# A change to a kernel

A Trainium2 kernel in raw Bass. Each change is traced through the code before it is run; then its result is given, and at the end why.

## The inputs

From the reference program:

~~~python
kernel_name = 'mk_prb_d2_jaxref_r4_2d0a06'
~~~

The reference program's inputs, by name, type and shape:

~~~text
L0_attn_seq_embeddings: float32 [8, 1024, 256]
L0_attn_in_proj_w: float32 [1024, 256]
L0_attn_conv_w: float32 [512, 1, 4]
L0_attn_conv_b: float32 [512]
L0_attn_x_proj_w: float32 [96, 512]
L0_attn_dt_proj_w: float32 [512, 64]
L0_attn_dt_proj_b: float32 [512]
L0_attn_A_log: float32 [512, 16]
L0_attn_D: float32 [512]
L0_attn_out_proj_w: float32 [256, 512]
L0_attn_ffn_w1: float32 [1024, 256]
L0_attn_ffn_b1: float32 [1024]
L0_attn_ffn_w2: float32 [256, 1024]
L0_attn_ffn_b2: float32 [256]
L0_ffn_scores: float32 [1024, 8]
L0_ffn_expert_weights: float32 [1024, 2]
L0_ffn_top_experts: int32 [1024, 2]
L0_ffn_w1: float32 [256, 2048]
L0_ffn_w2: float32 [2048, 256]
L1_attn_qkv_w: float32 [256, 768]
L1_attn_qkv_b: float32 [768]
L1_attn_w1_write: float32 [256, 64]
L1_attn_w2_write: float32 [256, 64]
L1_attn_w1_read: float32 [256, 64]
L1_attn_w2_read: float32 [256, 64]
L1_attn_memv_w: float32 [256, 256]
L1_attn_memv_b: float32 [256]
L1_attn_memg_w: float32 [256, 16]
L1_attn_memg_b: float32 [16]
L1_attn_mem_scale: float32 [16]
L1_attn_out_w: float32 [256, 256]
L1_attn_out_b: float32 [256]
L1_attn_J: float32 [6, 6]
L1_attn_decays: float32 [16]
L1_ffn_W1: float32 [1024, 256]
L1_ffn_b1: float32 [1024]
L1_ffn_W2: float32 [256, 1024]
L1_ffn_b2: float32 [256]
L1_ffn_scale: float32 []
~~~

## The kernel

This version passes the check below. Parts that the changes do not touch are left out, as marked.

~~~python
from contextlib import ExitStack
import concourse.bass as bass
from concourse import mybir
F32 = mybir.dt.float32
F32R = mybir.dt.float32r
BF16 = mybir.dt.bfloat16
ALU = mybir.AluOpType
ACT = mybir.ActivationFunctionType
AX_X = mybir.AxisListType.X
P = 128
B, S, D = 8, 1024, 256
NT = S // P
KD = D // P
HALF = 512
NC = S // HALF
TC = HALF // P
DI, NS, DTR, NCONV = 512, 16, 64, 4
MI = DI // P
FF = 1024
MF = FF // P
ME = 2048 // P
# ... lines 22 to 28 stand in the diff
EPS = 1e-5
LN_UNITS = [("xt", c, k) for c in range(NC) for k in range(KD)]
WEIGHTS = [("in", KD * 2 * DI), ("xproj", MI * (DTR + 2 * NS)), ("dt", DI), ("oproj", MI * D), ("qk", KD * 2 * D), ("ta", KD * 464), ("tb", KD * 320), ("out", KD * D),
# ... lines 32 to 37 left out
    at, out = 0, {}
# ... lines 39 to 45 left out
def ring_plan(units):
    plan, owner, count = {}, {}, {"a": 0, "v": 0}
    for n, (name, banks, drainers) in enumerate(units):
        need = {"a": 0, "v": 0}
        for bank in banks:
            for who, k in owner.get(bank, {}).items():
                need[who] = max(need[who], k)
        for who in drainers:
            count[who] += 1
        for bank in banks:
            owner[bank] = {who: count[who] for who in drainers}
        assert name not in plan
        plan[name] = (banks, n + 1, need, dict(owner[banks[0]]))
# ... lines 59 to 80 left out
MD = MI // ND
# ... lines 82 to 88 left out
W_SLOTS = 6
# ... lines 90 to 133 left out
    at, out = 0.0, []
    for i in range(NH + 2):
        at = max(at, float(i * STEPS))
# ... lines 137 to 144 left out
def put(table, at, task, end=NH * STEPS):
# ... lines 146 to 209 left out
def layer1_names():
    out = [(("1",) + u, "a") for u in LN_UNITS]
    for t in range(NT):
        out += [(("pa", t), "av"), (("pb", t), "av")]
    out += [(("lt", c), "a") for c in range(NC)]
    out += [(("jw", c), "a") for c in range(NC)]
# ... lines 216 to 224 stand in the diff
    return [(jt, ch) for ch in range(NC) for jt in range(TC * (ch + 1))]
def max_width(it, ch):
    return min(HALF, (it + 1) * P - ch * HALF)
def exp_width(jt, ch):
    return min(HALF, (ch + 1) * HALF - jt * P)
def attention_events():
    sm = [("sm", g, it, ch) for g in range(NG) for it, ch in max_chunks()]
    st = [("st", g, jt, ch) for g in range(NG) for jt, ch in exp_chunks()]
    per_max, per_exp = len(max_chunks()), len(exp_chunks())
    ev, turn = [], []
    def maxima(i):
        if i < len(sm):
            ev.append(sm[i])
        if 0 < i - ROWS_LAG < len(sm) and (i - ROWS_LAG + 1) % per_max == 0:
# ... lines 239 to 256 stand in the diff
    for _, _, jt, ch in EXPS:
# ... lines 258 to 270 stand in the diff
EXPS = [e for e in EVENTS if e[0] == "st"]
RING_COLS = 4 * S
# ... lines 273 to 284 stand in the diff
    out = [(("zt", k, c), "a") for c in range(NC) for k in range(KD)]
    out += [(("e1", k, c), "v") for k in range(KD) for c in range(NC)]
    out += [(("e2", q), "v") for q in range(MF // 2)]
    for c in range(NC):
        out += [(("g", c, m), "a") for m in range(MF)]
# ... lines 290 to 297 stand in the diff
        def sb(name, shape, dt=F32, where=ctx):
            return where.enter_context(nc.sbuf_tensor(name, shape, dt))
        def sem(name):
            return ctx.enter_context(nc.semaphore(name))
# ... lines 302 to 305 left out
        def place(at, *buffers):
            views = []
            for name, shape, *dt in buffers:
                views.append(nc.alloc_sbuf_tensor_at(name, shape, dt[0] if dt else F32, offset=at))
                n = 4
                for extent in shape[1:]:
                    n *= extent
                at += -(-n // 32) * 32
            assert at <= arena_end, (at, arena_end)
            return views + [at]
        def param(name):
            a, b = P_AT[name]
            return p_all[:, a:b]
        ident = param("ident")
# ... lines 320 to 334 left out
        xm1, delta1, du1, h0, _ = place(
            par1_at, ("xm1", [P, MI, HALF]), ("delta1", [P, MI, HALF]), ("du1", [P, MI, HALF]), ("h0", [P, MF, HALF]))
        yT, _ = place(raw_at, ("yT", [P, MI, HALF]))
        moe2, moe_h, _ = place(par1_at, ("moe2", [P, ME, D]), ("moe_h", [P, 3, HALF]))
        moe1, _ = place(par1_at + 3 * MI * HALF * 4, ("moe1", [P, KD, ME * P]))
# ... lines 340 to 343 left out
        (w_l1, x_row, xn1, xT, ident_b, mask_b, out_bias, ln1_stats, ln1_mv, ln1_rstd, l1_at) = place(
            arena_at, ("w_l1", [P, W_COLS - L0_COLS]), ("x_row", [P, NT, D]), ("xn1", [P, NT, D]),
            ("xT", [P, KD, S + 1]), ("ident_b", [P, P], BF16), ("mask_b", [P, 2, P], BF16), ("out_bias", [P, D]),
            ("ln1_stats", [P, NT, 6]), ("ln1_mv", [P, NT, 2]), ("ln1_rstd", [P, NT]))
        assert arena_at + 4 * (W_COLS - L0_COLS) <= after_scan
        def weight(name, k=None):
# ... lines 350 to 383 stand in the diff
            return ps[:, tt // 2, (tt % 2) * D:(tt % 2 + 1) * D]
        def state_bank(k):
            return ps[:, DECAY_BANKS[k % len(DECAY_BANKS)], :]
# ... lines 387 to 391 left out
        weights1_in = sem("weights1_in")
# ... lines 393 to 445 left out
        drained_a = sem("drained_a")
        drained_v = sem("drained_v")
# ... lines 448 to 455 left out
        rows_in = sem("rows_in")
# ... lines 457 to 459 left out
        lines_sqrt = sem("lines_sqrt")
        lines_done = sem("lines_done")
        feat_w_done = sem("feat_w_done")
        feat_r_done = sem("feat_r_done")
# ... lines 464 to 490 stand in the diff
                nc.tensor.wait_ge(drained_a, need["a"])
            if need["v"]:
                nc.tensor.wait_ge(drained_v, need["v"])
            return ps[:, banks[0]:banks[-1] + 1, :].rearrange("p b n -> p (b n)")
        def full(eng, plan, unit):
            banks, ready, _, _ = plan[unit]
            eng.wait_ge(ring_filled, ready)
            return ps[:, banks[0]:banks[-1] + 1, :].rearrange("p b n -> p (b n)")
        def drained(eng, plan, unit, who):
            eng.wait_ge(drained_a if who == "a" else drained_v, plan[unit][3][who])
        chain = {"v": 0, "a": 0, "p": 0}
        def link(who, ins):
            chain[who] += 1
            signal = {"v": chain_v, "a": chain_a, "p": chain_p}[who]
            ins.then_inc(signal, 1)
            {"v": nc.vector, "a": nc.scalar, "p": nc.gpsimd}[who].wait_ge(signal, chain[who])
# ... lines 507 to 519 left out
        def tokens(t, n=P, shift=1):
            return slice(shift + t * P, shift + t * P + n)
# ... lines 522 to 533 left out
        def _(sp):
# ... lines 535 to 578 left out
            sp.dma_start(w_l1[:, :], w_in[:, L0_COLS:W_COLS]).then_inc(weights1_in, 16)
            for task in SP_AT[NH * GROUPS]:
                row_task(task)
# ... lines 582 to 587 stand in the diff
                    sp.wait_ge(xn_done, NT)
                sp.wait_ge(l1_clear, 1)
                for r in range(8):
                    sp.dma_start(even[r:r + 1, (r % 4) * D:(r % 4 + 1) * D], xn1[1 + 2 * r:2 + 2 * r, 0, :])\
# ... lines 592 to 639 stand in the diff
                                 done[:, i, :, :]).then_inc(out_left, 16)
                sp.wait_ge(out_left, 16 * (NT // 2))
                end_round(sp, b + 2, leader=True)
        @block.tensor
        def _(pe):
            mm, tp = nc.tensor.matmul, nc.tensor.transpose
            def mlp_down(plan, unit, tag_hidden, down, first, last_one):
                drained(pe, plan, unit, "a")
# ... lines 648 to 651 left out
            def side(unit):
                kind, j = unit[0], unit[1]
                bank = claim(L0_PLAN, unit)
                half = slice((j % NC) * HALF, (j % NC + 1) * HALF)
# ... lines 656 to 747 left out
            def add_y(j, e, u, d):
                slot = piece_of(j, e, u, d) % W_SLOTS
                for t in range(TC):
                    last = mm(acc_tile(t)[:, d * P:(d + 1) * P], heavy[:, slot, t * P:(t + 1) * P], ident,
                              is_transpose=True, start=(u == 0 and d == 0 and t % 2 == 0), stop=(u == NS),
                              skip_group_check=True)
# ... lines 754 to 769 left out
            def attention():
                plan = ROW_PLAN
# ... lines 772 to 788 stand in the diff
                                      start=False, stop=True, skip_group_check=True)
                        last.then_inc(ring_filled, 1)
                    elif kind == "mt":
# ... lines 792 to 842 stand in the diff
                plan = ROW_PLAN
                for unit in LN_UNITS:
                    _, c, k = unit
# ... lines 846 to 852 left out
                for t in range(NT):
# ... lines 854 to 860 left out
                    for k in range(KD):
                        mm(bank[:, 0:D], xT[:, k, tokens(t)], tb[:, k, 0:D], start=(k == 0), stop=(k == KD - 1),
                           skip_group_check=True)
# ... lines 864 to 881 left out
                pe.wait_ge(feat_r_done, 1)
                pe.wait_ge(feat_w_done, 1)
                for ch in range(FCH):
                    for c in range(NC):
                        for name, feat in (("fw", feat_w), ("fr", feat_r)):
                            bank = claim(plan, (name, ch, c))
                            for tt in range(TC):
# ... lines 889 to 904 stand in the diff
                for t in range(NT):
                    for ch in range(FCH):
# ... lines 907 to 913 stand in the diff
                        bank = claim(plan, ("zt", k, c))
                        pe.wait_ge(z_done, 1)
# ... lines 916 to 918 left out
                pe.wait_ge(rows_in, 160)
# ... lines 920 to 961 left out
        def _(act):
            def f(out_, in_, func, **kw):
                return nc.scalar.activation(out_, in_, func, **kw)
# ... lines 965 to 1092 left out
            def keep_xT(plan, prefix):
                for unit in LN_UNITS:
                    _, c, k = unit
                    bank = full(act, plan, prefix + unit)
                    f(xT[:, k, tokens(TC * c, HALF)], bank, ACT.Copy).then_inc(drained_a, 1)
            def hidden(plan, tag, c, n_hidden, func, bias, dst, base):
                for m in range(n_hidden):
                    bank = full(act, plan, (tag, c, m))
                    if base + m >= 3:
                        act.wait_ge(h_read, base + m - 2)
                    kw = {"bias": bias[:, m:m + 1]} if bias is not None else {}
# ... lines 1104 to 1133 stand in the diff
                for t in range(NT):
                    bank = full(act, plan, ("pa", t))
                    f(pt1[:, t, 64:128], bank[:, D:D + 64], ACT.Copy).then_inc(tap_done, 1)
                    f(pt2[:, t, :], bank[:, D + 64:D + 192], ACT.Copy).then_inc(drained_a, 1)
                    bank = full(act, plan, ("pb", t))
                    f(pt1[:, t, 0:64], bank[:, D:D + 64], ACT.Copy).then_inc(drained_a, 1)
                act.wait_ge(lines_sq, 1)
                f(norm[:, :], norm[:, :], ACT.Sqrt).then_inc(lines_sqrt, 1)
                for c in range(NC):
                    bank = full(act, plan, ("lt", c))
                    f(linesT[:, c * HALF:(c + 1) * HALF], bank[0:6 * H, :], ACT.Copy).then_inc(drained_a, 1)
                for c in range(NC):
# ... lines 1146 to 1163 stand in the diff
                        bank = full(act, plan, ("zt", k, c))
                        f(zT[:, k, c * HALF:(c + 1) * HALF], bank, ACT.Copy).then_inc(drained_a, 1)
                if b + 1 < B:
# ... lines 1167 to 1173 left out
        def _(dve):
# ... lines 1175 to 1253 left out
            for c in range(NC):
                dve.wait_ge(h_read, ME * (c + 1))
                for tt in range(TC):
                    t = TC * c + tt
                    ins = V.scalar_tensor_tensor(mix[:, t, :], acc_tile(tt), ew_sum[:, t:t + 1], mix[:, t, :],
# ... lines 1259 to 1299 left out
            def normalise(n):
# ... lines 1301 to 1309 left out
                for t in range(NT):
                    V.tensor_scalar(xn1[:, t, :], xn1[:, t, :], ln1_mv[:, t, 0:1], ln1_rstd[:, t:t + 1], ALU.subtract,
                                    ALU.mult).then_inc(xn_done, 1)
            def line_coordinates(t):
                dve.wait_ge(outer_done, t + 1)
                o = outer[:, t % 2]
                at = 0
                for i in range(3):
                    last = V.tensor_tensor(lines[:, t, :, at:at + 3 - i], o[:, :, i, i + 1:4], o[:, :, i + 1:4, i],
# ... lines 1319 to 1340 stand in the diff
                    drained(dve, plan, ("pb", t), "a")
                    V.tensor_tensor(z[:, t, :], bank[:, 0:D], param("mvb"), ALU.add).then_inc(drained_v, 1)
                    if t >= 1:
# ... lines 1344 to 1361 left out
                for ch in range(FCH):
                    for c in range(NC):
                        bank = full(dve, plan, ("fw", ch, c))
                        g = gsum[:, ch % 2]
                        V.tensor_tensor_scan(g[:, 1 + c * HALF:1 + (c + 1) * HALF],
                                             rate.broadcast_to([FR, HALF]), bank[0:FR, :],
                                             g[:, HALF:HALF + 1] if c else 0.0, ALU.mult, ALU.add)\
                            .then_inc(drained_v, 1)
                        drained(dve, plan, ("fw", ch, c), "v")
# ... lines 1371 to 1377 stand in the diff
                dve.wait_ge(sig_done, 2)
                link("v", V.tensor_tensor(mem_in[:, :, :], mem_in[:, :, :], gate_in[:, :, :], ALU.mult))
                link("v", V.tensor_reduce(gate8[:, :], mem_in[:, :, :], AX_X, ALU.add))
                link("v", V.tensor_scalar(gate8[:, :], gate8[:, :], 1.0 / H, None, ALU.mult))
                for t in range(NT):
                    last = V.tensor_scalar(z[:, t, :], z[:, t, :], gate8[:, t:t + 1], None, ALU.mult)
                last.then_inc(gates_read, 1)
# ... lines 1385 to 1391 stand in the diff
                        g, it, ch = e[1:]
# ... lines 1393 to 1426 stand in the diff
                        link("v", V.reciprocal(rden[:, :, :], bank[:, :, :, DH]))
                        V.tensor_tensor(seq[:, :, :, :], bank[:, :, :, 0:DH],
                                        rden[:, :, :].unsqueeze(3).broadcast_to([P, NT, 2, DH]), ALU.mult)\
                            .then_inc(drained_v, 1)
                        drained(dve, plan, e, "v")
                        part = z[:, :, g * 2 * DH:(g + 1) * 2 * DH]
                        last = V.tensor_tensor(part, part, seq[:, :, :, :].rearrange("p t h d -> p t (h d)"), ALU.add)
                last.then_inc(z_done, 1)
# ... lines 1435 to 1441 stand in the diff
                for k in range(KD):
                    for c in range(NC):
                        bank = full(dve, plan, ("e1", k, c))
                        half = slice(c * HALF, (c + 1) * HALF)
                        V.scalar_tensor_tensor(g1[:, k, half], bank, scale, w1[:, k, half], ALU.mult, ALU.add)\
                            .then_inc(drained_v, 1)
                for q in range(MF // 2):
                    bank = full(dve, plan, ("e2", q))
                    V.scalar_tensor_tensor(g2[:, 2 * q:2 * q + 2, :], bank.rearrange("p (k n) -> p k n", k=2), scale,
                                           w2[:, 2 * q:2 * q + 2, :], ALU.mult, ALU.add).then_inc(drained_v, 1)
# ... lines 1452 to 1471 left out
        def _(pool):
# ... lines 1473 to 1490 left out
            for g in range(NH * GROUPS):
# ... lines 1492 to 1498 left out
                G.tensor_tensor(drive[:, g % DRIVE_SLOTS, :, :], du[j % 2][:, e * MD:(e + 1) * MD, :],
                                wide(bc_wide[:, g % BC_SLOTS, 0, :], MD), ALU.mult).then_inc(driven, 1)
                if n == 0:
                    for d in range(MD):
# ... lines 1503 to 1505 left out
                        G.tensor_scalar(heavy[:, piece % W_SLOTS, :], xm[j % 2][:, m, :], param("dskip")[:, m:m + 1],
                                        None, ALU.mult).then_inc(skip_done, 1)
# ... lines 1508 to 1522 stand in the diff
                        pool.wait_ge(lines_read, t - 1)
                    a = pt1[:, t, :].rearrange("p (l i) -> p l i", i=4)
                    b = pt2[:, t, :].rearrange("p (l i) -> p l i", i=4)
# ... lines 1526 to 1553 stand in the diff
def _slices(w):
    k = w.shape[0] // P
# ... lines 1556 to 1591 left out
    sel = np.zeros((P, VC), f32)
# ... lines 1593 to 1628 left out
~~~

## The check

Each version is built for the chip and then run in the instruction-level simulator with its race detector on. The run must end, and the outputs must be finite and agree with the reference within bounds. A version can fail by a data race, a semaphore race, a deadlock, NaN or inf, wrong values, a read of memory that it has not written, or a refusal by the build. The simulator fills memory that was never written with NaN and refuses most reads of bytes that still belong to an earlier tile. The race detector takes semaphore waits and drains, with what follows from them, as order. Queue order serves between TensorE's matmuls and transposes, except in the row-tile case below; on another engine it does not order a compute instruction's write after an earlier compute instruction's read, whatever the distance. It also counts as data races, when nothing orders them, two engines on one PSUM bank and 32-partition quadrant, reads included; two matmuls from different row tiles of one tiling mode into one bank and quadrant; and two Pool instructions in which different Q7 cores both read or both write the same 16 partitions, the cores being counted from each operand's start partition. A wait on an engine's compute instruction covers its earlier compute instructions. Most reads of SBUF or PSUM bytes last written under another tensor's name are refused, padding included.

## Change 1, to the kernel above

~~~diff
--- before.py
+++ after.py
@@ -22,7 +22,8 @@
 H, DH, NG = 16, 16, 8
 VC = 2 * (DH + 1)
 VW = 64
-SLOTS = 4
+NQ = 4
+VP = 32
 NPQ = 21
 FCH = 3
 FR = 7 * H
@@ -216,9 +217,8 @@
     for ch in range(FCH):
         for c in range(NC):
             out += [(("fw", ch, c), "v"), (("fr", ch, c), "v")]
-    out += [(("qk", 0, i, c), "av") for i in range(2) for c in range(NC)]
-    out += [(("ms",), "v")]
-    return out + [(("qk", 1, i, c), "av") for i in range(2) for c in range(NC)]
+    out += [(("qk", quad, i, c), "a") for quad in range(NQ) for i in range(2) for c in range(NC)]
+    return out + [(("ms",), "v")]
 def max_chunks():
     return [(it, ch) for it in range(NT) for ch in range(it // TC + 1)]
 def exp_chunks():
@@ -239,18 +239,19 @@
             ev.append(("mt", (i - ROWS_LAG) // per_max))
     for i in range(MAX_LEAD):
         maxima(i)
-    for u in range(len(st) + PV_LAG + TURN_LAG):
+    for u in range(len(st) + PV_LAG + TURN_LAG + 1):
         if u < len(st):
             ev.append(st[u])
-        if 0 <= u - PV_LAG < len(st):
-            ev.append(("pv",) + st[u - PV_LAG][1:])
-            if (u - PV_LAG + 1) % per_exp == 0:
-                turn.append((u + TURN_LAG, (u - PV_LAG) // per_exp))
-        if turn and turn[0][0] == u:
-            ev.append(("ot", turn.pop(0)[1]))
+        if 0 <= u - PV_LAG < len(st) and (u - PV_LAG) % 2:
+            _, g, jt, ch = st[u - PV_LAG]
+            ev.append(("pv", g, jt, ch))
+            if jt == TC * (ch + 1) - 1:
+                turn.append((u + 1, ("turn", g, ch)))
+                if ch == NC - 1:
+                    turn.append((u + 1 + TURN_LAG, ("ot", g)))
+        while turn and turn[0][0] == u:
+            ev.append(turn.pop(0)[1])
         maxima(MAX_LEAD + u)
-        if 0 <= u - LO_LAG < len(st):
-            ev.append(("lo",) + st[u - LO_LAG][1:])
     return ev
 def exps_plan():
     plan, at = [], 0
@@ -258,13 +259,12 @@
         width = 2 * exp_width(jt, ch)
         if at + width > RING_COLS:
             at = 0
-        need = max([n + 1 for n, (a, w, _) in enumerate(plan) if a < at + width and at < a + w], default=0)
+        need = max([n // 2 + 1 for n, (a, w, _) in enumerate(plan) if a < at + width and at < a + w], default=0)
         plan.append((at, width, need))
         at += width
     return plan
 MAX_LEAD = 20
 ROWS_LAG = 2
-LO_LAG = 1
 PV_LAG = 3
 TURN_LAG = 2
 EVENTS = attention_events()
@@ -273,12 +273,10 @@
 EXPS_AT = exps_plan()
 LAST_MAX = ("sm", NG - 1, NT - 1, NC - 1)
 WIDE = [[4, 5], [6, 7], [0, 1]]
-def lo_on_pool(jt, ch):
-    return not (ch == 1 and jt in (1, 3, 5))
 def last_exp(g):
     return ("st", g, NT - 1, NC - 1)
 def wide_units():
-    who = {"sm": "v", "st": "a", "mt": "av", "ot": "v"}
+    who = {"sm": "v", "st": "a", "mt": "v", "ot": "v"}
     units = [e for e in EVENTS if e[0] in who]
     return [(e, WIDE[i % 3], who[e[0]]) for i, e in enumerate(units)]
 def tail_names():
@@ -290,8 +288,6 @@
     return out
 L0_PLAN = ring_plan(layer0_units())
 ROW_PLAN = ring_plan(narrow(layer1_names()) + wide_units() + narrow(tail_names()))
-def lo_count(u, who):
-    return sum(1 for e in EXPS[:u] if lo_on_pool(*e[2:]) == (who == "p"))
 def build(nc, x_in, w_in, p_in, moe1_in, moe2_in, resid, out):
     ctx = ExitStack()
     with ctx:
@@ -350,34 +346,22 @@
             a, b = W_AT[name]
             v = w_l0[:, a:b] if b <= L0_COLS else w_l1[:, a - L0_COLS:b - L0_COLS]
             return v if k is None else v.rearrange("p (k n) -> p k n", k=k)
-        (vals, z, rows, rden, seq, smax, smax2, body_at) = place(
-            l1_at, ("vals", [P, NT * H * VC + VW], F32R), ("z", [P, NT, D]), ("rows", [P, 2, S], F32R),
-            ("rden", [P, NT, 2]), ("seq", [P, NT, 2, DH]), ("smax", [P, NT, H]),
-            ("smax2", [P, NT - TC, 2, NC]))
-        vals_pad = vals[:, NT * H * VC:]
-        vals_by_head = vals[:, 0:NT * H * VC].rearrange("p (t h s d) -> p t h s d", t=NT, h=H, s=2)
-        even, odd, odd_hi = (rows[0:8, 0, :].bitcast(F32), rows[0:8, 1, 0:D].bitcast(F32),
-                             rows[0:8, 1, D:2 * D].bitcast(F32))
-        neg_hi, neg_lo = rows[32:34, 0, :], rows[32:34, 1, :]
-        zero_rows = rows[64:66, 0, :]
+        (vals, z, rows, rden, seq, smax, smax2, sel4, qk_bias, wq4, qs, ks, body_at) = place(
+            l1_at, ("vals", [P, NT, H, VP]), ("z", [P, NT, D]), ("rows", [8, S + 2 * D]),
+            ("rden", [P, NT, 2]), ("seq", [P, NT, 2, DH]), ("smax", [P, 2, NT, VW]),
+            ("smax2", [P, NT - TC, 2, NC]), ("sel4", [P, VC]), ("qk_bias", [P, 2, 4]),
+            ("wq4", [P, KD, 2, NQ, P]), ("qs", [P, NQ, S]), ("ks", [P, NQ, S]))
+        even, odd, odd_hi = rows[:, 0:S], rows[:, S:S + D], rows[:, S + D:]
         (pt1, pt2, outer, lines, norm, linesT, jlines, feat_w, feat_r, gsum, prod, gate_in, mem_in,
          gate8, _) = place(
-            body_at + NT * D * 4, ("pt1", [P, NT, 2 * 4 * H]), ("pt2", [P, NT, 2 * 4 * H]),
+            body_at, ("pt1", [P, NT, 2 * 4 * H]), ("pt2", [P, NT, 2 * 4 * H]),
             ("outer", [P, 2, 2 * H, 4, 4]), ("lines", [P, NT, 2 * H, 6]), ("norm", [P, NT * 2 * H]),
             ("linesT", [6 * H, S]), ("jlines", [P, NT, H, 6]), ("feat_w", [P, NT, NPQ * H]),
             ("feat_r", [P, NT, NPQ * H]), ("gsum", [FR, 2, S + 1]), ("prod", [P, FCH, S]),
             ("gate_in", [P, NT, H]), ("mem_in", [P, NT, H]), ("gate8", [P, NT]))
-        v_sum = feat_r[:, :, 0:D]
-        qs, ks, pt_at = place(body_at, ("qs", [P, SLOTS, S], F32R), ("ks", [P, SLOTS, S], F32R))
-        exps, exps_hi, *parts1, oT, _ = place(
-            pt_at, ("exps", [P, RING_COLS]), ("exps_hi", [P, RING_COLS], F32R),
-            *[(f"part1{i}", [P, S], F32R) for i in range(4)], ("oT", [P, S]))
-        exps_lo, _ = place(pt_at, ("exps_lo", [P, RING_COLS], F32R))
-        *parts0, _ = place(pt_at, *[(f"part0{i}", [P, S], F32R) for i in range(4)])
-        parts = [parts0, parts1]
-        zT, g1, g2, h1, done, _ = place(
-            body_at, ("zT", [P, KD, S]), ("g1", [P, KD, FF]), ("g2", [P, MF, D]), ("h1", [P, 3, HALF]),
-            ("done", [P, NT // 2, 2, D]))
+        exps, oT, zT, g1, g2, h1, done, _ = place(
+            body_at, ("exps", [P, RING_COLS]), ("oT", [P, S]), ("zT", [P, KD, S]), ("g1", [P, KD, FF]),
+            ("g2", [P, MF, D]), ("h1", [P, 3, HALF]), ("done", [P, NT // 2, 2, D]))
         ps = ctx.enter_context(nc.psum_tensor("ps", [P, 8, 512], F32))
         pv_acc = ps[:, 2:4, :].rearrange("p b n -> p (b n)")
         def acc_tile(tt):
@@ -464,27 +448,18 @@
         sig_done = sem("sig_done")
         gates_read = sem("gates_read")
         maxed = sem("maxed")
-        stacks_clear = sem("stacks_clear")
         pt_read = sem("pt_read")
-        exps_hi_done = sem("exps_hi_done")
-        exps_lo_v = sem("exps_lo_v")
-        exps_lo_p = sem("exps_lo_p")
-        v_summed = sem("v_summed")
-        vals_hi = sem("vals_hi")
         vals_done = sem("vals_done")
         oT_done = sem("oT_done")
         z_done = sem("z_done")
         out_sum = sem("out_sum")
         out_left = sem("out_left")
-        q_in = [sem(f"q_in{g}") for g in range(NG)]
-        k_in = [sem(f"k_in{g}") for g in range(NG)]
-        neg_in = [sem(f"neg_in{g}") for g in range(NG)]
+        setup1_p = sem("setup1_p")
+        bias_in = sem("bias_in")
         per_round = [
             x_loaded, chain_v, chain_a, chain_p, ring_filled, drained_a, drained_v, xn_done, ln_var, ln_sqrt, resid_in,
             tap_done, h_read, acc_read, l1_clear, rows_in, outer_done, lines_read, lines_sq,
-            lines_sqrt, gates_read, lines_done, feat_w_done, feat_r_done, sig_done, maxed, stacks_clear,
-            pt_read, exps_hi_done, exps_lo_v, exps_lo_p, v_summed, vals_hi,
-            vals_done, oT_done, z_done, out_sum, out_left] + q_in + k_in + neg_in
+            lines_sqrt, gates_read, lines_done, feat_w_done, feat_r_done, sig_done, maxed, pt_read, vals_done, oT_done, z_done, out_sum, out_left]
         def claim(plan, unit):
             banks, _, need, _ = plan[unit]
             if need["a"]:
@@ -582,6 +557,12 @@
             sp.wait_ge(x_kept, 16 * B)
             end_round(sp, 1, leader=True)
             sp.dma_start(xn1[:, :, :], resid[1].rearrange("(t p) d -> p t d", p=P)).then_inc(x_loaded, 16)
+            sp.wait_ge(setup1_p, 1)
+            for half in range(2):
+                for head in range(4):
+                    row = DH * (4 * half + head)
+                    sp.dma_start(qk_bias[VP * head + 1:VP * head + 1 + DH, half, :],
+                                 param("qkb")[row:row + DH, :]).then_inc(bias_in, 16)
             for b in range(B):
                 sp.dma_start(x_row[:, :, :], resid[b + 1].rearrange("(t p) d -> p t d", p=P)).then_inc(resid_in, 16)
                 if b == 0:
@@ -592,48 +573,11 @@
                       .then_inc(rows_in, 16)
                 sp.dma_start(odd, xn1[2:18:2, 0, :]).then_inc(rows_in, 16)
                 sp.dma_start(odd_hi[4:8, :], xn1[10:18:2, 0, :]).then_inc(rows_in, 16)
-                sp.wait_ge(stacks_clear, 1)
                 if b + 1 < B:
                     sp.wait_ge(rows_in, 160)
                     drained(sp, ROW_PLAN, ("1", "xt", NC - 1, KD - 1), "a")
                     sp.dma_start(xn1[:, :, :], resid[b + 2].rearrange("(t p) d -> p t d", p=P))\
                       .then_inc(x_loaded, 16)
-                def stack(g):
-                    group = g // 4
-                    q_hi, q_lo, k_hi, k_lo = parts[group]
-                    for i in range(2):
-                        for who in "av":
-                            drained(sp, ROW_PLAN, ("qk", group, i, 1), who)
-                    if g >= SLOTS:
-                        full(sp, ROW_PLAN, last_exp(g - SLOTS))
-                        for row in (48, 112):
-                            sp.dma_start(qs[row:row + 2, g % SLOTS, :].bitcast(F32), zero_rows.bitcast(F32))\
-                              .then_inc(q_in[g], 16)
-                    for half in range(2):
-                        for hi, lo, dst, signal, order in ((q_hi, q_lo, qs, q_in, "hhl"),
-                                                           (k_hi, k_lo, ks, k_in, "hlh")):
-                            j = 2 * (g % 4) + half
-                            for r, part in enumerate(order):
-                                src = hi if part == "h" else lo
-                                row = 64 * half + DH * r
-                                sp.dma_start(dst[row:row + DH, g % SLOTS, :].bitcast(F32),
-                                             src[DH * j:DH * (j + 1), :].bitcast(F32)).then_inc(signal[g], 16)
-                def maxima_rows(g):
-                    for who in "av":
-                        drained(sp, ROW_PLAN, ("mt", g), who)
-                    for row, part in ((48, neg_hi), (49, neg_lo)):
-                        sp.dma_start(qs[row:128:64, g % SLOTS, :].bitcast(F32), part.bitcast(F32))\
-                          .then_inc(neg_in[g], 16)
-                stack(0)
-                stack(1)
-                maxima_rows(0)
-                stack(2)
-                stack(3)
-                maxima_rows(1)
-                for g in range(2, NG):
-                    maxima_rows(g)
-                    if g + 2 < NG:
-                        stack(g + 2)
                 for i in range(NT // 2):
                     sp.wait_ge(out_sum, i + 1)
                     sp.dma_start(out[b, 2 * i * P:(2 * i + 2) * P, :].rearrange("(t p) d -> p t d", p=P),
@@ -772,17 +716,17 @@
                 u = 0
                 for e in EVENTS:
                     kind, g = e[0], e[1]
+                    quad, first = g // 2, VW * (g % 2)
+                    heads = [slice(first + VP * i, first + VP * (i + 1)) for i in range(2)]
                     if kind == "sm":
                         it, ch = e[2], e[3]
                         both = claim(plan, e)
                         if it == 0:
-                            pe.wait_ge(q_in[g], 96 if g < SLOTS else 128)
-                            pe.wait_ge(k_in[g], 96)
+                            drained(pe, plan, ("qk", quad, 1, NC - 1), "a")
                         n, diagonal = max_width(it, ch), it // TC == ch
-                        for i in range(2):
-                            head = slice(i * 64, i * 64 + 64)
-                            last = mm(both[:, i * HALF:i * HALF + n], qs[head, g % SLOTS, it * P:(it + 1) * P],
-                                      ks[head, g % SLOTS, ch * HALF:ch * HALF + n], start=True, stop=not diagonal,
+                        for i, head in enumerate(heads):
+                            last = mm(both[:, i * HALF:i * HALF + n], qs[head, quad, it * P:(it + 1) * P],
+                                      ks[head, quad, ch * HALF:ch * HALF + n], start=True, stop=not diagonal,
                                       skip_group_check=True)
                         for i in range(2) if diagonal else ():
                             last = mm(both[:, i * HALF + n - P:i * HALF + n], ident_b[:, :], mask_b[:, 0, :],
@@ -792,51 +736,48 @@
                         both = claim(plan, e)
                         pe.wait_ge(maxed, g + 1)
                         for it in range(NT):
-                            last = tp(both[0:2, it * P:(it + 1) * P], smax[:, it, 2 * g:2 * g + 2], ident)
+                            last = mm(both[first:first + VW, it * P:(it + 1) * P], smax[:, g % 2, it, :], ident,
+                                      start=True, stop=True, skip_group_check=True)
                         last.then_inc(ring_filled, 1)
                     elif kind == "st":
                         jt, ch = e[2], e[3]
                         both = claim(plan, e)
                         if jt == 0 and ch == 0:
-                            pe.wait_ge(neg_in[g], 32)
+                            drained(pe, plan, ("mt", g), "v")
                         n, diagonal = exp_width(jt, ch), jt // TC == ch
                         at = (ch + 1) * HALF - n
-                        for i in range(2):
-                            head = slice(i * 64, i * 64 + 64)
-                            last = mm(both[:, i * HALF:i * HALF + n], ks[head, g % SLOTS, jt * P:(jt + 1) * P],
-                                      qs[head, g % SLOTS, at:at + n], start=True, stop=not diagonal,
+                        for i, head in enumerate(heads):
+                            last = mm(both[:, i * HALF:i * HALF + n], ks[head, quad, jt * P:(jt + 1) * P],
+                                      qs[head, quad, at:at + n], start=True, stop=not diagonal,
                                       skip_group_check=True)
                         for i in range(2) if diagonal else ():
                             last = mm(both[:, i * HALF:i * HALF + P], ident_b[:, :], mask_b[:, 1, :], start=False,
                                       stop=True, skip_group_check=True)
                         last.then_inc(ring_filled, 1)
                     elif kind == "pv":
-                        jt, ch = e[2], e[3]
+                        ch = e[3]
                         if u == 0:
-                            pe.wait_ge(vals_done, 1)
-                        pe.wait_ge(exps_hi_done, u + 1)
-                        if jt == 0 and g:
+                            pe.wait_ge(vals_done, NT)
+                        drained(pe, plan, ("st",) + e[1:], "a")
+                        if e[2] == 1 and g:
                             pe.wait_ge(oT_done, NC * (g - 1) + ch + 1)
-                        at, n = EXPS_AT[u][0], exp_width(jt, ch)
-                        into = slice((ch + 1) * HALF - n, (ch + 1) * HALF)
-                        for part in (exps_hi, exps_lo):
-                            if part is exps_lo:
-                                if lo_on_pool(jt, ch):
-                                    pe.wait_ge(exps_lo_p, lo_count(u + 1, "p"))
-                                else:
-                                    pe.wait_ge(exps_lo_v, lo_count(u + 1, "v"))
+                        for parity in range(2):
+                            jt = e[2] - 1 + parity
+                            at, n = EXPS_AT[u][0], exp_width(jt, ch)
+                            into = slice((ch + 1) * HALF - n, (ch + 1) * HALF)
                             for i in range(2):
-                                first = (jt * H + 2 * g + i) * VC
-                                last = mm(pv_acc[i * VW:(i + 1) * VW, into], vals[:, first:first + VW].bitcast(F32),
-                                          part[:, at + i * n:at + (i + 1) * n].bitcast(F32), start=(jt == 0 and part is exps_hi),
-                                          stop=(jt == TC * (ch + 1) - 1 and part is exps_lo), skip_group_check=True)
+                                tile = VP * (2 * parity + i)
+                                last = mm(pv_acc[tile:tile + VP, into], vals[:, jt, 2 * g + i, :],
+                                          exps[:, at + i * n:at + (i + 1) * n], start=jt < 2,
+                                          stop=jt >= TC * (ch + 1) - 2, skip_group_check=True)
+                            u += 1
                         last.then_inc(pt_read, 1)
-                        u += 1
                     elif kind == "ot":
                         both = claim(plan, e)
                         pe.wait_ge(oT_done, NC * (g + 1))
                         for t in range(NT):
-                            last = mm(both[:, t * VC:(t + 1) * VC], oT[:, t * P:(t + 1) * P], param("sel"),
+                            used = VW if t == 0 else P
+                            last = mm(both[:, t * VC:(t + 1) * VC], oT[0:used, t * P:(t + 1) * P], sel4[0:used, :],
                                       start=(t == 0), stop=(t == NT - 1), skip_group_check=True)
                         last.then_inc(ring_filled, 1)
             def layer1(b):
@@ -889,16 +830,16 @@
                                 last = tp(bank[0:FR, tt * P:(tt + 1) * P],
                                           feat[:, TC * c + tt, ch * FR:(ch + 1) * FR], ident)
                             last.then_inc(ring_filled, 1)
-                w = weight("qk", KD)
-                def project(g):
+                if b == 0:
+                    pe.wait_ge(setup1_p, 2)
+                for quad in range(NQ):
                     for i in range(2):
                         for c in range(NC):
-                            bank = claim(plan, ("qk", g, i, c))
+                            bank = claim(plan, ("qk", quad, i, c))
                             for k in range(KD):
-                                last = mm(bank, w[:, k, i * D + g * P:i * D + (g + 1) * P],
-                                          xT[:, k, tokens(TC * c, HALF)], start=(k == 0), stop=(k == KD - 1))
+                                last = mm(bank, wq4[:, k, i, quad, :], xT[:, k, tokens(TC * c, HALF)],
+                                          start=(k == 0), stop=(k == KD - 1))
                             last.then_inc(ring_filled, 1)
-                project(0)
                 bank = claim(plan, ("ms",))
                 drained(pe, plan, ("fr", FCH - 1, NC - 1), "v")
                 pick = param("sumpq").rearrange("p (c h) -> p c h", c=FCH)
@@ -907,7 +848,6 @@
                         last = mm(bank[:, t * H:(t + 1) * H], prod[0:FR, ch, t * P:(t + 1) * P], pick[0:FR, ch, :],
                                   start=(ch == 0), stop=(ch == FCH - 1))
                 last.then_inc(ring_filled, 1)
-                project(1)
                 attention()
                 for c in range(NC):
                     for k in range(KD):
@@ -1104,30 +1044,26 @@
                     f(dst[:, (base + m) % 3, :], bank, func, **kw).then_inc(drained_a, 1)
             def attention():
                 plan = ROW_PLAN
-                u = 0
+                u = added = 0
                 for e in EVENTS:
-                    if e[0] == "mt":
-                        g = e[1]
-                        both = full(act, plan, e)
-                        if g:
-                            act.wait_ge(neg_in[g - 1], 32)
-                        f(neg_hi, both[0:2, :], ACT.Copy, scale=-1.0).then_inc(drained_a, 1)
-                    elif e[0] == "st":
+                    if e[0] == "st":
                         n = exp_width(e[2], e[3])
                         both = full(act, plan, e).rearrange("p (i n) -> p i n", i=2)
-                        if u == 0:
-                            for slot in range(SLOTS):
-                                act.wait_ge(q_in[slot], 96)
-                                act.wait_ge(k_in[slot], 96)
                         at, width, used = EXPS_AT[u]
                         if used:
                             act.wait_ge(pt_read, used)
                         f(exps[:, at:at + width].rearrange("p (i n) -> p i n", i=2), both[:, :, 0:n], ACT.Exp,
                           scale=float(DH) ** -0.5).then_inc(drained_a, 1)
-                        drained(act, plan, e, "a")
-                        f(exps_hi[:, at:at + width], exps[:, at:at + width], ACT.Copy)\
-                            .then_inc(exps_hi_done, 1)
                         u += 1
+                    elif e[0] == "pv":
+                        added += 1
+                    elif e[0] == "turn":
+                        g, ch = e[1], e[2]
+                        half = slice(ch * HALF, (ch + 1) * HALF)
+                        act.wait_ge(pt_read, added)
+                        if g and ch == 0:
+                            full(act, plan, ("ot", g - 1))
+                        f(oT[:, half], pv_acc[:, half], ACT.Copy).then_inc(oT_done, 1)
             def layer1(b):
                 plan = ROW_PLAN
                 keep_xT(plan, ("1",))
@@ -1146,18 +1082,18 @@
                     bank = full(act, plan, ("jw", c))
                     f(jlines[:, TC * c:TC * (c + 1), :, :].rearrange("p t h j -> p (t h j)"), bank[:, 0:TC * 6 * H],
                       ACT.Copy).then_inc(drained_a, 1)
-                def keep_hi(g):
-                    for i, hi in enumerate((parts[g][0], parts[g][2])):
+                if b == 0:
+                    act.wait_ge(bias_in, 128)
+                for quad in range(NQ):
+                    for i, dst in enumerate((qs, ks)):
                         for c in range(NC):
-                            bank = full(act, plan, ("qk", g, i, c))
-                            f(hi[:, c * HALF:(c + 1) * HALF], bank, ACT.Identity,
-                              bias=param("qkb")[:, 2 * i + g:2 * i + g + 1]).then_inc(drained_a, 1)
-                keep_hi(0)
+                            bank = full(act, plan, ("qk", quad, i, c))
+                            f(dst[:, quad, c * HALF:(c + 1) * HALF], bank, ACT.Identity,
+                              bias=qk_bias[:, quad % 2, 2 * i + quad // 2:2 * i + quad // 2 + 1]).then_inc(drained_a, 1)
                 drained(act, plan, ("ms",), "v")
                 f(mem_in[:, :, :], mem_in[:, :, :], ACT.Sigmoid).then_inc(sig_done, 1)
                 f(gate_in[:, :, :], gate_in[:, :, :], ACT.Sigmoid).then_inc(sig_done, 1)
                 act.wait_ge(gates_read, 1)
-                keep_hi(1)
                 attention()
                 for c in range(NC):
                     for k in range(KD):
@@ -1319,22 +1255,14 @@
                                            ALU.subtract)
                     at += 3 - i
                 last.then_inc(lines_read, 1)
-            def keep_lo(g):
-                for i, (hi, lo) in enumerate((parts[g][0:2], parts[g][2:4])):
-                    for c in range(NC):
-                        bank = full(dve, ROW_PLAN, ("qk", g, i, c))
-                        drained(dve, ROW_PLAN, ("qk", g, i, c), "a")
-                        half = slice(c * HALF, (c + 1) * HALF)
-                        V.scalar_tensor_tensor(lo[:, half], bank, param("qkb")[:, 2 * i + g:2 * i + g + 1],
-                                               hi[:, half].bitcast(F32), ALU.add, ALU.subtract)\
-                            .then_inc(drained_v, 1)
             def memory():
                 plan = ROW_PLAN
                 V.memset(gsum[:, :, 0:1], 0.0)
                 for t in range(NT):
                     bank = full(dve, plan, ("pa", t))
                     drained(dve, plan, ("pa", t), "a")
-                    V.tensor_tensor(v_sum[:, t, :], bank[:, 0:D], param("vb"), ALU.add).then_inc(v_summed, 1)
+                    V.tensor_tensor(vals[:, t, :, 0:DH], bank[:, 0:D].rearrange("p (h d) -> p h d", h=H),
+                                    param("vb").rearrange("p (h d) -> p h d", h=H), ALU.add).then_inc(vals_done, 1)
                     V.tensor_tensor(gate_in[:, t, :], bank[:, 448:464], param("mgb"), ALU.add)\
                         .then_inc(drained_v, 1)
                     bank = full(dve, plan, ("pb", t))
@@ -1371,7 +1299,6 @@
                         bank = full(dve, plan, ("fr", ch, c))
                         V.scalar_tensor_tensor(prod[0:FR, ch, c * HALF:(c + 1) * HALF], g[:, c * HALF:(c + 1) * HALF],
                                                rate, bank[0:FR, :], ALU.mult, ALU.mult).then_inc(drained_v, 1)
-                keep_lo(0)
                 bank = full(dve, plan, ("ms",))
                 V.tensor_tensor(mem_in[:, :, :], bank[:, 0:NT * H].rearrange("p (t h) -> p t h", t=NT),
                                 wide(param("mscale"), NT), ALU.mult).then_inc(drained_v, 1)
@@ -1385,7 +1312,6 @@
                 dve.wait_ge(gates_read, 1)
             def attention():
                 plan = ROW_PLAN
-                u = made = 0
                 for e in EVENTS:
                     kind = e[0]
                     if kind == "sm":
@@ -1393,34 +1319,17 @@
                         both = full(dve, plan, e).rearrange("p (i n) -> p i n", i=2)[:, :, 0:max_width(it, ch)]
                         if it == TC and ch == 0 and g:
                             dve.wait_ge(maxed, g)
-                        into = smax[:, it, 2 * g:2 * g + 2] if it < TC else smax2[:, it - TC, :, ch]
+                        into = smax[:, g % 2, it, 0:VW:VP] if it < TC else smax2[:, it - TC, :, ch]
                         V.tensor_reduce(into, both, AX_X, ALU.max).then_inc(drained_v, 1)
                         if it == NT - 1 and ch == NC - 1:
                             drained(dve, plan, e, "v")
-                            V.tensor_reduce(smax[:, TC:, 2 * g:2 * g + 2], smax2[:, :, :, :], AX_X, ALU.max)\
+                            V.tensor_reduce(smax[:, g % 2, TC:, 0:VW:VP], smax2[:, :, :, :], AX_X, ALU.max)\
                                 .then_inc(maxed, 1)
-                    elif kind == "lo":
-                        if not lo_on_pool(*e[2:]):
-                            dve.wait_ge(exps_hi_done, made + 1)
-                            at, width, _ = EXPS_AT[made]
-                            V.tensor_tensor(exps_lo[:, at:at + width], exps[:, at:at + width],
-                                            exps_hi[:, at:at + width].bitcast(F32), ALU.subtract)\
-                                .then_inc(exps_lo_v, 1)
-                        made += 1
                     elif kind == "mt":
-                        drained(dve, plan, e, "a")
-                        V.scalar_tensor_tensor(neg_lo, full(dve, plan, e)[0:2, :], -1.0,
-                                               neg_hi.bitcast(F32), ALU.mult, ALU.subtract)\
-                            .then_inc(drained_v, 1)
-                    elif kind == "pv":
-                        g, jt, ch = e[1:]
-                        u += 1
-                        if jt == TC * (ch + 1) - 1:
-                            half = slice(ch * HALF, (ch + 1) * HALF)
-                            dve.wait_ge(pt_read, u)
-                            if g and ch == 0:
-                                full(dve, plan, ("ot", g - 1))
-                            V.tensor_copy(oT[:, half], pv_acc[:, half]).then_inc(oT_done, 1)
+                        g = e[1]
+                        pair = slice(VW * (g % 2), VW * (g % 2 + 1))
+                        V.tensor_tensor(qs[pair, g // 2, :], qs[pair, g // 2, :], full(dve, plan, e)[pair, :],
+                                        ALU.subtract).then_inc(drained_v, 1)
                     elif kind == "ot":
                         g = e[1]
                         bank = full(dve, plan, e)[:, 0:NT * VC].rearrange("p (t h d) -> p t h d", t=NT, h=2)
@@ -1435,7 +1344,6 @@
             def layer1(b):
                 plan = ROW_PLAN
                 memory()
-                keep_lo(1)
                 attention()
                 scale = param("scale")
                 w1, w2 = weight("g1", KD), weight("g2", MF)
@@ -1508,15 +1416,33 @@
             for task in POOL_AT[NH * GROUPS]:
                 row_task(task)
             end_round(pool, 1)
+            def setup():
+                G.memset(qk_bias[:, :, :], 0.0)
+                for head in range(4):
+                    last = G.memset(qk_bias[VP * head:VP * head + 1, :, 2:4], 1.0)
+                last.then_inc(setup1_p, 1)
+                G.memset(smax[:, :, :, :], 0.0)
+                G.memset(vals[:, :, :, DH], 1.0)
+                G.memset(vals[:, :, :, DH + 1:], 0.0)
+                for i in range(2):
+                    last = G.tensor_tensor(sel4[:, i * (DH + 1):(i + 1) * (DH + 1)],
+                                           ident[:, VP * i:VP * i + DH + 1],
+                                           ident[:, VW + VP * i:VW + VP * i + DH + 1], ALU.add)
+                link("p", G.memset(wq4[:, :, :, :, :], 0.0))
+                pool.wait_ge(weights1_in, 16)
+                w = weight("qk", KD)
+                for k in range(KD):
+                    for i in range(2):
+                        last = G.tensor_copy(
+                            wq4[:, k, i, :, :].rearrange("p q (h c) -> p (q h) c", h=4)[:, :, 1:1 + DH],
+                            w[:, k, i * D:(i + 1) * D].rearrange("p (h d) -> p h d", h=H))
+                last.then_inc(setup1_p, 1)
             def layer1(b):
                 plan = ROW_PLAN
                 if b == 0:
-                    link("p", G.memset(zero_rows.bitcast(F32), 0.0))
+                    setup()
                 G.memset(odd_hi, 0.0)
                 G.memset(even, 0.0).then_inc(l1_clear, 1)
-                G.memset(vals_by_head[:, :, :, 0, DH].bitcast(F32), 1.0)
-                G.memset(vals_by_head[:, :, :, 1, DH].bitcast(F32), 0.0)
-                G.memset(vals_pad.bitcast(F32), 0.0)
                 for t in range(NT):
                     drained(pool, plan, ("pb", t), "a")
                     if t >= 2:
@@ -1526,28 +1452,8 @@
                     G.tensor_tensor(outer[:, t % 2], a.unsqueeze(3).broadcast_to([P, 2 * H, 4, 4]),
                                     b.unsqueeze(2).broadcast_to([P, 2 * H, 4, 4]), ALU.mult)\
                         .then_inc(outer_done, 1)
-                by_head = v_sum.rearrange("p t (h d) -> p t h d", h=H)
-                pool.wait_ge(v_summed, NT)
-                G.tensor_copy(vals_by_head[:, :, :, 0, 0:DH], by_head).then_inc(vals_hi, 1)
-                pool.wait_ge(vals_hi, 1)
-                G.tensor_tensor(vals_by_head[:, :, :, 1, 0:DH], by_head,
-                                vals_by_head[:, :, :, 0, 0:DH].bitcast(F32), ALU.subtract).then_inc(vals_done, 1)
-                pool.wait_ge(vals_done, 1)
                 pool.wait_ge(lines_done, 1)
                 products(G, feat_r, lines[:, :, H:2 * H, :]).then_inc(feat_r_done, 1)
-                pool.wait_ge(feat_r_done, 1)
-                pool.wait_ge(feat_w_done, 1)
-                pool.wait_ge(rows_in, 160)
-                link("p", G.memset(qs[:, :, :].bitcast(F32), 0.0))
-                G.memset(ks[:, :, :].bitcast(F32), 1.0).then_inc(stacks_clear, 1)
-                pool.wait_ge(stacks_clear, 1)
-                for u, (_, _, jt, ch) in enumerate(EXPS):
-                    if lo_on_pool(jt, ch):
-                        pool.wait_ge(exps_hi_done, u + 1)
-                        at, width, _ = EXPS_AT[u]
-                        G.tensor_tensor(exps_lo[:, at:at + width], exps[:, at:at + width],
-                                        exps_hi[:, at:at + width].bitcast(F32), ALU.subtract)\
-                            .then_inc(exps_lo_p, 1)
             for b in range(B):
                 layer1(b)
                 end_round(pool, b + 2)
~~~

### Trace

1. Hunks in order.
   - Constants: SLOTS becomes NQ=4 and VP=32.
   - Plan: "qk" units go per quad and drain on "a" only.
   - Events: "pv" covers pairs, "turn" is new, "lo" is gone, `exps_plan` counts pairs.
   - `wide_units`: "mt" drains on "v".
   - Placement: new `vals`, `rows`, `smax`, `sel4`, `qk_bias`, `wq4`, `qs`, `ks`; the split buffers leave.
   - Semaphores: `setup1_p` and `bias_in` arrive; the stack and split ones leave.
   - SP: eight bias DMAs are added and the stacking is removed.
   - PE: K=32 score matmuls, "mt" as a matmul, "pv" in four 32-column tiles, "ot" with `sel4`.
   - ACT: writes `qs`/`ks`, the exps and `oT`.
   - DVE: writes `vals`, subtracts maxima in `qs`.
   - Pool: new `setup()`; split work removed.

2. Layout of heads. `wq4` puts head h of quad q at columns 32h+1..32h+16. For g, `quad = g // 2` and `first = 64*(g % 2)`, so the head is 4·quad+2(g%2)+i = 2g+i. The bias column `2 * i + quad // 2` and row `DH * (4 * half + head)` match the former 2i+group. Row 0 of each 32 is 0 in `qs` and 1.0 in `ks` (bias columns 2:4). After `qs - mt`, row 0 is minus the maximum, and the product gives q·k − max. The arithmetic is right.

3. Events. There are 8·12 = 96 "st" entries. Pairs fire at u=4, 6, …, 98. The last turn is at u=99 and the last "ot" at u=101; `range(96+3+2+1)` ends at 101, so none is lost. The pending list stays sorted: after a group ends at u, "turn" is u+1, "ot" is u+3, and the next turn is u+5.

4. Could the exps ring deadlock? Entries 0..4 take 1024, 768, 512, 256, 1024 columns; entry 5 wraps to 0 and needs pair 0, issued at u=4. Entry 7 sits at 2048..3072, overlaps entry 4 and needs three pairs; the third is issued just after st 8. Only one "sm" lies between st 7 and st 8, so st 8 claims another bank pair. The dense place is u=17, where "ot", "sm" and "mt" make st 18 reuse st 17's banks. Entry 17 occupies 1024..2048 and overlaps up to entry 12, so it needs pair 7, issued at u=16. At other u≡5 mod 12, the last four widths total 2816 and wrap waste is under 1024, so below 4096: the needed pair always precedes. No cycle appears.

5. PSUM in "pv". `start=jt < 2` clears each parity's own quadrants only. For ch=0, jt=1 has width 384, so columns 0..127 at partitions 64..127 are not written by attention. `oT` copies them, yet `used = VW if t == 0 else P` keeps them out of the product. Whether banks 2 and 3 were written there in layer 0 lies in omitted lines (DECAY_BANKS). ACT waits `pt_read` before the copy, and the next group's pair waits `oT_done`, so engine overlap on banks 2 and 3 is closed.

6. Scores. The two K=32 row tiles of one score unit write different banks (i*HALF), so no same-mode row-tile collision occurs between them. "ot" mixes K=64 and K=128, which are different modes. "mt" writes 64 partitions at 0 or 64, and DVE reads the same ones. `qs[pair]` is rewritten only after the fill of "mt", hence after that group's "sm" reads; the other pair's rows are untouched.

7. First writers. `smax` zeros, the `vals` ones and `sel4` precede `setup1_p` 2, on which PE waits before "qk" and so before its later reads of them; the later DVE writes of `smax` follow through `ring_filled`. `exps` reuses feature bytes after `gates_read` and the "ms" drain. Removed `stacks_clear` leaves SP with `rows_in` 160 and the LN drain before reloading `xn1`.

8. Pool `setup()`. `G.memset(qk_bias[:, :, :], 0.0)` starts at partition 0, so core k writes partitions 16k..16k+15: core 2 writes 32..47, core 4 writes 64..79, core 6 writes 96..111. Next comes `G.memset(qk_bias[VP * head:VP * head + 1, :, 2:4], 1.0)`. For head 0 the start is partition 0 and core 0 serves both. For head 1 the operand starts at partition 32, and cores are counted from the operand's start, so core 0 writes partition 32. Does anything order it after core 2's zero? The first memset carries no increment and no `link`, unlike `link("p", G.memset(wq4[:, :, :, :, :], 0.0))` a few lines later. The Trainium skill's page "GPSIMD Engine Reference" states that consecutive Pool instructions are no barrier between Q7 cores and, for a Pool instruction that reads partitions a different core wrote in the preceding one, that a wait on the producer's semaphore is needed.

9. Could a later wait close it? `setup1_p` 1 is raised by the last of these memsets and is awaited by SP, after both writes have been issued. It orders the bias DMAs, not the two memsets. The same bytes, columns 2:4 at partitions 32, 64 and 96, are written by both. Different cores writing the same 16 partitions is one of the named races. If the zero landed last, `ks` row 0 would lose its 1.0.

10. The rest of `setup()`: the `vals` memsets are disjoint and start at partition 0; `sel4` reads `ident` from partition 0; `wq4` is linked before its copies. No second core mismatch there.

11. Weighing: the unlinked overlap in step 8 occurs on every schedule, once, at the start of layer 1 for b=0, before any attention. The stale PSUM of step 5 comes later and is masked. The forecast is that the race detector stops the version on the `qk_bias` memsets, a data race.

Verdict before the run: it fails with a data race (chance of passing: 17 in 100).

### Result

The version failed with a data race.

~~~text
RaceCondition: Single-core race (core 0)
WRITE(qk_bias_103) without proper synchronization with prior op WRITE(qk_bias_103) which is Pool instruction #646, but this WRITE is only synchronized with Pool instructions through #645.
Prior Instruction I-46853 :  PL Memset out=[dt.float32@qk_bias_103_set:[[8, 128], [1, 8]]] mode=Const constant=0 
Current Instruction I-46854 :  PL Memset out=[dt.float32@qk_bias_103_set+2:[[8, 1], [4, 2], [1, 2]]] mode=Const constant=1065353216 
~~~

## Trying a fix

Step 8 found it. Pool #646 (I-46853) is the unlinked `qk_bias` zero; I-46854, at `+2` on one partition, is already head 0's memset, synchronized only through #645. A wait must separate them; `smax`'s memset likewise follows heads 1 to 3 with different cores on their partitions.

~~~diff
--- before.py
+++ after.py
@@ -1418,8 +1418,9 @@
             end_round(pool, 1)
             def setup():
-                G.memset(qk_bias[:, :, :], 0.0)
+                link("p", G.memset(qk_bias[:, :, :], 0.0))
                 for head in range(4):
                     last = G.memset(qk_bias[VP * head:VP * head + 1, :, 2:4], 1.0)
                 last.then_inc(setup1_p, 1)
+                pool.wait_ge(setup1_p, 1)
                 G.memset(smax[:, :, :, :], 0.0)
                 G.memset(vals[:, :, :, DH], 1.0)
~~~

`link` completes the zero before any head writes ones; the `setup1_p` wait finishes the four head memsets before `smax` is cleared from partition 0. The first increment comes from Pool itself, ahead of the wait, so no deadlock arises, and the later increment to 2 follows it. The main risk is a fault hidden until now in attention, such as the unwritten `pv_acc` columns of step 5. A pass is more likely than not. Chance of passing: 68 in 100.

The patched version passed the check.

The run confirms that the two waits, taken together, clear the race and that the forecast's hidden fault did not show; it was not run on a chip. The patch cures the fault and keeps all of the change, giving up only Q7 overlap between the memsets in `setup()`. The `link` and the `setup1_p` wait were not tested apart, so the need for the second rests on the check's rule about Pool cores.

## Why change 1 failed

The deciding rule comes from the message: a Pool write over bytes of an earlier Pool write needs that write's completion, even where one core serves both. Before the change no `qk_bias` existed: ACT took its bias from `param("qkb")`.

Whether one core's two writes can land out of order on a chip is left open. At heads 1 to 3 core 0 rewrites what cores 2, 4 and 6 zeroed, and the Trainium skill's GPSIMD page calls consecutive Pool instructions no barrier, so a chip is exposed.

The trace in hindsight. The forecast was right. Step 8 decided it, by the two memsets and the missing `link`; step 9 correctly showed that `setup1_p` 1 does not order them. Step 8 set head 0 aside with "core 0 serves both", true, yet that is the pair reported, and step 9's "partitions 32, 64 and 96" leaves out partition 0. Step 10's "No second core mismatch there" overlooks that `smax` is cleared from partition 0 after the memsets of heads 1 to 3, which by the check's wording puts different cores on the same partitions; no run tested that alone. One detail of step 4 is false: at u=17 it is "mt" that reuses st 17's banks, while st 18 takes those of "ot". Counted from that step's own "pair 0", the pair issued at u=16 is pair 6, the seventh. The verdict rests on neither point. The patched version keeps the ring, "turn" and score lines, so step 4's finding of no cycle stands on that pass; step 5's state of banks 2 and 3 rested on left-out lines.

To carry over. When a Pool instruction writes bytes that an earlier Pool instruction wrote, check that a wait or a drain orders the second after the first's completion, even where the same core serves both. By the check's wording, two Pool writes by different cores into the same 16 partitions need that order too, whichever tiles they belong to.
